# A change to a kernel

A Trainium2 kernel in raw Bass. Each change is traced through the code before it is run; then its result is given, and at the end why.

## The inputs

From the reference program:

~~~python
kernel_name = 'mk_seq_preln_d1_jaxref_r8_46ca5b'
_drawn_inputs = setup_inputs
def setup_inputs(seed: int=0):
    np.random.seed(seed)
    _w = jnp.asarray
    def _L0_attn_setup():
        import jax, jax.numpy as jnp
        import numpy as np
        D_MODEL = 128
        N_HEADS = 16
        D_HIDDEN = 512
        BATCH = 2
        N_CTX = 256
        def _split_heads(t, n_heads):
            B, S, D = t.shape
            return t.reshape(B, S, n_heads, D // n_heads).transpose(0, 2, 1, 3)
        key = jax.random.key(seed)
        ks = jax.random.split(key, 4)
        scale = 0.02
        x = jax.random.normal(ks[0], (BATCH, N_CTX, D_MODEL), dtype=jnp.float32)
        Wk = jax.random.normal(ks[1], (D_MODEL, D_MODEL), dtype=jnp.float32) * scale
        bk = jnp.zeros((D_MODEL,), dtype=jnp.float32)
        Wv = jax.random.normal(ks[2], (D_MODEL, D_HIDDEN), dtype=jnp.float32) * scale
        bv = jnp.zeros((D_HIDDEN,), dtype=jnp.float32)
        Wf = jax.random.normal(ks[3], (D_HIDDEN, D_MODEL), dtype=jnp.float32) * scale
        bf = jnp.zeros((D_MODEL,), dtype=jnp.float32)
        return {'x': x, 'Wk': Wk, 'bk': bk, 'Wv': Wv, 'bv': bv, 'Wf': Wf, 'bf': bf}
    _L0_attn_in = _L0_attn_setup()
    def _L0_ffn_setup():
        import jax, jax.numpy as jnp
        import numpy as np
        B, N, DIM = (2, 256, 128)
        HEADS, DIM_HEAD, EXPERTS = (8, 64, 8)
        SCALE = DIM_HEAD ** (-0.5)
        key = jax.random.key(seed)
        ks = jax.random.split(key, 6)
        dim_inner = HEADS * DIM_HEAD
        return {'x': jax.random.normal(ks[0], (B, N, DIM), jnp.float32), 'w_q': jax.random.normal(ks[1], (DIM, dim_inner), jnp.float32) * 0.02, 'w_k': jax.random.normal(ks[2], (DIM, dim_inner), jnp.float32) * 0.02, 'w_gate': jax.random.normal(ks[3], (DIM, HEADS * EXPERTS), jnp.float32) * 0.02, 'value_experts': jax.random.normal(ks[4], (EXPERTS, HEADS, DIM, DIM_HEAD), jnp.float32) * 0.02, 'output_experts': jax.random.normal(ks[5], (EXPERTS, HEADS, DIM_HEAD, DIM), jnp.float32) * 0.02}
    _L0_ffn_in = _L0_ffn_setup()
    _d = {'L0_attn_x': _L0_attn_in['x'], 'L0_attn_Wk': _L0_attn_in['Wk'], 'L0_attn_bk': _L0_attn_in['bk'], 'L0_attn_Wv': _L0_attn_in['Wv'], 'L0_attn_bv': _L0_attn_in['bv'], 'L0_attn_Wf': _L0_attn_in['Wf'], 'L0_attn_bf': _L0_attn_in['bf'], 'L0_ffn_w_q': _L0_ffn_in['w_q'], 'L0_ffn_w_k': _L0_ffn_in['w_k'], 'L0_ffn_w_gate': _L0_ffn_in['w_gate'], 'L0_ffn_value_experts': _L0_ffn_in['value_experts'], 'L0_ffn_output_experts': _L0_ffn_in['output_experts']}
    _x0 = _d['L0_attn_x']
    _d['L0_attn_x'] = jax.random.normal(jax.random.fold_in(jax.random.key(seed), 1), (8, 512, 128), dtype=_x0.dtype)
    del _x0
    return _d
def setup_inputs(seed=0):
    import zlib
    import numpy as np
    out = dict(_drawn_inputs(seed))
    spreads = {'L0_attn_bk': (0.0, 0.8), 'L0_attn_bv': (0.0, 0.738), 'L0_attn_bf': (0.0, 0.1)}
    factors = {'L0_attn_Wk': 8.0,
     'L0_attn_Wv': 8.0,
     'L0_attn_Wf': 5.086,
     'L0_ffn_w_q': 8.0,
     'L0_ffn_w_k': 8.0,
     'L0_ffn_w_gate': 8.0,
     'L0_ffn_value_experts': 8.0,
     'L0_ffn_output_experts': 8.0}
    for name, (base, spread) in spreads.items():
        noise = np.random.default_rng([zlib.crc32(name.encode()), seed]).standard_normal(out[name].shape)
        drawn = base * np.exp(spread * noise) if base else spread * noise
        out[name] = jnp.asarray(drawn.astype(out[name].dtype))
    for name, factor in factors.items():
        out[name] = (out[name] * factor).astype(out[name].dtype)
    return out
~~~

## The kernel

This version passes the check below. Parts that the changes do not touch are left out, as marked.

~~~python
import concourse.bass as bass
from concourse import mybir
from contextlib import ExitStack
from dataclasses import dataclass
F32 = mybir.dt.float32
F32R = mybir.dt.float32r
BF16 = mybir.dt.bfloat16
U32 = mybir.dt.uint32
U8 = mybir.dt.uint8
F8 = mybir.dt.float8e4
ALU = mybir.AluOpType
ACT = mybir.ActivationFunctionType
AX = mybir.AxisListType
B, S, D = 8, 512, 128
P = 128
T = S // P
E = 8
HEADS = {"A": 16, "F": 8}
DV = {"A": 32, "F": 64}
GROUPS = 4
HG = {k: HEADS[k] // GROUPS for k in "AF"}
SPLIT_AT = 2
# ... lines 23 to 28 stand in the diff
DH = D // HEADS["A"]
SLICES = T
PARTS = 3
STACK = PARTS * PARTS * DH
# ... lines 33 to 43 left out
ROWS = slice(0, 64), slice(64, P)
BANK = {("F", "xT", 0): 0, ("F", "gate", 0): 4, ("F", "gmT", 0): 4, ("A", "xT", 0): 7, ("A", "K", 0): 6,
# ... lines 46 to 51 stand in the diff
for u, values in ((4, (12, 14)), (5, (14, 22)), (6, (22, 24)), (7, (24, T * E))):
    FRONT += [("qk", u)] + [("moe1", n) for n in range(*values)]
BANK.update({("F", *step): n % 4 for n, step in enumerate(FRONT)})
NEGATE_AT, TRANSPOSE_AT, COPY_AT = 23, 27, 27
N_MAX = 2 * STAGES * HG["F"]
MAX_AT = {12 + 3 * m // 2: (m,) for m in range(N_MAX)}
def choices(n):
    return sum(e > 0 for t, e in VALUES[:n])
TURN = E + 2
# ... lines 61 to 63 left out
A_UNITS = STAGES * HG["A"]
FIRST_UNITS = 22
# ... lines 66 to 74 stand in the diff
OUTPUTS_F, OUTPUTS_PRE = 8, 6
POOL_UNITS = range(OUTPUTS_F, OUTPUTS_F + OUTPUTS_PRE)
OUTPUTS = {("F", u): [] for u in range(UNITS["F"])}
# ... lines 78 to 91 stand in the diff
    OUTPUTS_LAST["F", (14 + m // 2) if m < E else (18 + 3 * (m - E) // 4)].append(m)
def placed(f):
# ... lines 94 to 98 left out
    def count(self, batch, n):
        return max(self.per * batch + n, 0)
def build(nc, x, wk, bk, wv, bv, wf, bf, wq, wkf, wg, ve, oe, ident, consts, out):
    ctx = ExitStack()
    with ctx:
        def sb(name, shape, dt=F32):
            return ctx.enter_context(nc.sbuf_tensor(name, shape, dt))
        def sem(name, per=1):
# ... lines 107 to 116 left out
        ident_sb = sb("ident_sb", [P, P])
        ident_b = sb("ident_b", [P, P], BF16)
# ... lines 119 to 145 left out
        nm_a = sb("nm_a", [P, 2, 48], BF16)
        nm_f = sb("nm_f", [P, 2, 16])
        mt_a = sb("mt_a", [48, 2, P], BF16)
        mt_f = sb("mt_f", [16, 2, P])
# ... lines 150 to 173 left out
        ps_max = [bank("ps_max0"), bank("ps_max1")]
        ps_exp = [bank("ps_exp0"), bank("ps_exp1")]
# ... lines 176 to 182 stand in the diff
        onesb_d = nc.dram_tensor("onesb_d", (PARTS, 8192), BF16).ap()
        hot_d = nc.dram_tensor("hot_d", (64, S), U8).ap()
# ... lines 185 to 190 left out
            return {"A": sem(name + "A", a), "F": sem(name + "F", f)}
# ... lines 192 to 196 left out
        restacked_a = [sem(f"restacked_a{g}", 16 * RESTACK["A"]) for g in range(GROUPS)]
# ... lines 198 to 200 left out
        max_ready, max_done, den_done, s_ready, exp_done = (
            K2(n, UNITS["A"], UNITS["F"]) for n in ("max_ready", "max_done", "den_done", "s_ready", "exp_done"))
        neg_step = K2("neg_step", GROUPS * STEPS["A"], GROUPS * STEPS["F"])
        neg_ready, t_ready, t_done, ln_done = (K2(n, GROUPS, GROUPS) for n in ("neg_ready", "t_ready", "t_done", "ln_done"))
        mrow = {k: [sem(f"mrow{k}{n}", 2 * 16 * MROWS[k]) for n in range(2)] for k in "AF"}
        causal, pv_done = K2("causal", NST, NST), K2("pv_done", NST, NST)
# ... lines 207 to 218 left out
        moe1_ready, based, chosen, vf = (
            sem("moe1_ready", T * E), sem("based", T), sem("chosen", choices(T * E)), sem("vf", T))
# ... lines 221 to 227 left out
        def _(sp):
            o = gflat
            sp.dma_start(x_sb[:], x[0].rearrange("(t p) d -> p t d", p=P)).then_inc(x_in.sem, 16)
            sp.dma_start(ident_sb[:], ident).then_inc(w_in[0].sem, 16)
# ... lines 232 to 234 left out
            for dst, src in ((raw["wq"], wq), (raw["wkf"], wkf), (raw["wg"], wg),
                             (ve_raw, ve.rearrange("p (e n) -> p e n", n=S))):
                sp.dma_start(dst, src).then_inc(w_in[2].sem, 16)
# ... lines 238 to 262 left out
            def one_rows(f):
                sp.wait_ge(s_ready["A"].sem, s_ready["A"].count(f, UNITS["A"]))
                for dst, src in ((s2q, zeros_d[0:2]), (s2k, ones_d)):
                    for odd in range(2):
                        r = X_ROWS[odd]
                        sp.dma_start(dst[r:r + 2].rearrange("p (a b) n -> p b a n", b=2)[:, odd].bitcast(F32),
                                     src.rearrange("p (h n) -> p h n", n=S)[:, 0:4]).then_inc(restacked.sem, 16)
# ... lines 270 to 284 left out
            def maxima_rows(k, b, g):
                sp.wait_ge(t_done[k].sem, t_done[k].count(b, g + 1))
                if k == "A":
                    for m in range(PARTS):
                        dst, src = qs[STACK + m:STACK + m + 1, 4 * g:4 * g + 4], mt_a[16 * m:16 * m + 16, g % 2]
                        sp.dma_start(dst.rearrange("o h (t n) -> o (h t) n", n=P), src).then_inc(mrow[k][g % 2].sem, 16)
                else:
                    for odd in range(2):
                        r = X_ROWS[odd]
                        sp.dma_start(s2q[r:r + 2, 2 * g + odd].bitcast(F32).rearrange("m (t n) -> m t n", n=P),
                                     mt_f[8 * odd:8 * odd + 8, g % 2]).then_inc(mrow[k][g % 2].sem, 16)
# ... lines 296 to 327 left out
            def layer_f(f):
# ... lines 329 to 340 left out
                for g in range(GROUPS):
                    sp.wait_ge(s_ready["F"].sem, s_ready["F"].count(f, (g + 1) * STAGES * HG["F"]))
# ... lines 343 to 374 left out
        def _(pe):
# ... lines 376 to 381 left out
            def free(k, name, n, drained):
                i = BANK[(k, name, n)]
                if banks[i] is not None:
                    tally, *count = banks[i]
                    pe.wait_ge(tally.sem, tally.count(*count))
                banks[i] = drained
                return ps_m[i]
            def transposed(k, b):
                dst = free(k, "xT", 0, (xl_done[k], b, 1))
                for t in range(T):
                    pe.wait_ge(ln_xn[k].sem, ln_xn[k].count(b, t + 1))
                    last = nc.tensor.transpose(dst[:, t * P:t * P + P], xn[k][:, t, :], ident_sb[:])
                last.then_inc(xt_ready[k].sem, 1)
            def keys_a(a):
                pe.wait_ge(xl_done["A"].sem, xl_done["A"].count(a, 1))
                dst = free("A", "K", 0, (kf, a, 1))
                mm3(dst[:], wk_h[:], wk_l[:], xh[:], xl[:]).then_inc(k_ready.sem, 1)
            def value_a(a, t):
                if a > 0 and t == 0:
                    pe.wait_ge(sums_out["F"].sem, sums_out["F"].count(a - 1, 3))
                elif a > 0 and t == 1:
                    pe.wait_ge(exp_done["F"].sem, exp_done["F"].count(a - 1, UNITS["F"]))
                dst = free("A", "V", t, (va, a, t + 1))
                r = slice(t * P, t * P + P)
                mm3(dst[:], xh[:, r], xl[:, r], wv_h[:], wv_l[:]).then_inc(v_ready.sem, 1)
            def project_f(f):
                pe.wait_ge(xl_done["F"].sem, xl_done["F"].count(f, 1))
                dst = free("F", "gate", 0, (gate_exp, f, 1))
# ... lines 410 to 413 left out
                for kind, u in FRONT:
# ... lines 415 to 421 left out
                    dst = free("F", "qk", u, (qk_lo, f, u + 1))
# ... lines 423 to 425 left out
            def expert_value(f, n):
                if True:
                    t, e = VALUES[n]
                    r = slice(t * P, t * P + P)
                    dst = free("F", "moe1", n, (based, f, t + 1) if e == 0 else (chosen, f, choices(n + 1)))
                    mm3(dst[:], xh[:, r], xl[:, r], ve_h[:, e], ve_l[:, e]).then_inc(moe1_ready.sem, 1)
                    if n == TRANSPOSE_AT:
                        maxima_transposed("F", f, 0)
                    if n == NEXT_X_AT and f + 1 < B:
                        transposed("A", f + 1)
                    for u in MAX_AT.get(n, ()):
                        if u == 0:
                            pe.wait_ge(restacked.sem, restacked.count(f, 16 * RESTACK["F"]))
                        g, m = divmod(u, STAGES * HG["F"])
# ... lines 440 to 447 left out
            def gates_transposed(f):
                dst = free("F", "gmT", 0, (gmt_done, f, 1))
                pe.wait_ge(gt_ready.sem, gt_ready.count(f, 1))
                for t in range(T):
                    last = nc.tensor.transpose(dst[:].bitcast(BF16)[0:64, t * P:t * P + P], hot_b[:, t, :], ident_b[:])
# ... lines 453 to 465 left out
            def max_unit(k, b, g, n):
                j, part_ = n // STAGES, n % STAGES
                h, u = g * HG[k] + j, g * STAGES * HG[k] + n
                if u >= 2:
                    pe.wait_ge(max_done[k].sem, max_done[k].count(b, u - 1))
                elif k == "A":
                    if max_done["F"].count(b, 0):
                        pe.wait_ge(max_done["F"].sem, max_done["F"].count(b, 0))
# ... lines 474 to 477 left out
                dst = ps_max[u % 2]
                if part_ == 0:
                    last = score(k, dst[:], h, (Q[k], tile(3)), (KK[k], slice(0, S)), False)
                elif part_ == 1:
                    score(k, dst[:, 0:256], h, (Q[k], tile(1)), (KK[k], tile(0, 2)), False)
                    n0 = P if k == "A" else 2 * P
                    last = score(k, dst[:, 256:256 + n0], h, (Q[k], tile(0)), (KK[k], slice(0, n0)), False)
                else:
# ... lines 486 to 508 stand in the diff
                elif s == 1:
                    last = score(k, dst[:, 0:384], h, (KK[k], tile(1)), (Q[k], tile(1, 3)), True)
                else:
                    score(k, dst[:, 256:512], h, (KK[k], tile(2)), (Q[k], tile(2, 2)), True)
                    n0 = P if k == "A" else 2 * P
                    last = score(k, dst[:, 256 - n0:256], h, (KK[k], tile(3)), (Q[k], slice(S - n0, S)), True)
                last.then_inc(s_ready[k].sem, 1)
            def weigh(k, b, n):
                g, s, w = n // STAGES, n % STAGES, DV[k]
                pe.wait_ge(causal[k].sem, causal[k].count(b, n + 1))
                if s == 0:
                    if g >= 2:
                        if sums_out[k].count(b, g - 1):
                            pe.wait_ge(sums_out[k].sem, sums_out[k].count(b, g - 1))
                    elif k == "A":
                        if sums_out["F"].count(b - 1, g + GROUPS - 1):
                            pe.wait_ge(sums_out["F"].sem, sums_out["F"].count(b - 1, g + GROUPS - 1))
                    elif g == 0:
                        pe.wait_ge(sums_out["A"].sem, sums_out["A"].count(b, GROUPS - 1))
                        if b + 1 < B:
                            pe.wait_ge(kf.sem, kf.count(b + 1, 1))
                    else:
                        pe.wait_ge(gelu_done.sem, gelu_done.count(b, 1 + T))
                        if b + 1 < B:
                            pe.wait_ge(q_r.sem, q_r.count(b + 1, 1))
                            pe.wait_ge(xl_done["A"].sem, xl_done["A"].count(b + 1, 1))
                blocks = {0: [(0, 0, 0, S)], 1: [(1, 1, 0, 384)], 2: [(2, 2, P, 384), (3, 3, 0, P)]}[s]
                for kt, qt, c0, c1 in blocks:
                    for j in range(HG[k]):
                        h = g * HG[k] + j
                        last = mm(ps_o[g % 2][j * w:j * w + w, qt * P:S], val[:, kt, h * w:h * w + w],
                                  pt[:, (n % 2) * 4 + j, c0:c1], start=kt == 0, stop=kt == 3)
                last.then_inc(pv_done[k].sem, 1)
            def idle_product(columns):
                mm(ps_m[BANK["F", "acc", 0]][:, 0:columns], ident_sb[:],
                   wf_sb[:].rearrange("p g d -> p (g d)")[:, 0:columns], start=True, stop=True)
            def product(f, u):
# ... lines 546 to 548 left out
                if u == 0:
                    free("F", "acc", 0, (acc_copied, f, 1))
# ... lines 551 to 554 left out
                mm(ps_m[1][:], oe_sb[:, u], chosen_o(f, u), start=u == 0, stop=u == T * E - 1).then_inc(at_used.sem, 1)
# ... lines 556 to 559 left out
            def outputs_end(f):
                dst = free("F", "out", 0, (y_done, f, 1))
                pe.wait_ge(acc_copied.sem, acc_copied.count(f, 1))
                for t in range(T):
                    last = nc.tensor.transpose(dst[:, t * P:t * P + P], at[:, 0, t * P:t * P + P], ident_sb[:])
                last.then_inc(out_ready.sem, 1)
            def rows_arrived(a, g):
                pe.wait_ge(mrow["A"][g % 2].sem, mrow["A"][g % 2].count(a, 16 * MROWS["A"] * (g // 2 + 1)))
# ... lines 568 to 574 stand in the diff
                    if a > 0 and VALUE_AT.get(n):
# ... lines 576 to 583 stand in the diff
                    elif a == 0:
                        idle_product(IDLE)
                    if a == 0 and g == 1 and m == n_units // 2 - 1:
                        maxima_transposed("A", a, 0)
                for g in range(GROUPS):
                    if g > 0:
                        rows_arrived(a, g)
                    for s in range(STAGES):
# ... lines 592 to 599 stand in the diff
                                max_unit("A", a, 3, LATE[u])
                            if OUTPUTS.get(("A", u)):
                                outputs(a - 1, "A", u)
                            elif u in PRODUCTS_AT:
# ... lines 604 to 611 stand in the diff
                for g in range(GROUPS):
                    if g + 2 < GROUPS:
                        stacks_made(f, g + 2)
                    pe.wait_ge(mrow["F"][g % 2].sem, mrow["F"][g % 2].count(f, 16 * MROWS["F"] * (g // 2 + 1)))
                    for s in range(STAGES):
                        n = g * STAGES + s
                        for j in range(HG["F"]):
                            u = n * HG["F"] + j
                            score_unit("F", f, g, s, j)
                            if g + 2 < GROUPS:
                                max_unit("F", f, g + 2, s * HG["F"] + j)
                            outputs(f, "F", u)
                            if f + 1 < B and u == PREP["K"]:
                                keys_a(f + 1)
                            if f + 1 < B:
                                for first in FIRST.get(u, ()):
                                    g_a, m = divmod(first, A_UNITS)
                                    if m == 0:
                                        pe.wait_ge(restacked_a[g_a].sem, restacked_a[g_a].count(f + 1, 16 * RESTACK["A"]))
                                    max_unit("A", f + 1, g_a, m)
                                if u == TRANSPOSE_A:
                                    maxima_transposed("A", f + 1, 0)
                            if s == 1 and j == 0 and g + 1 < GROUPS:
                                maxima_transposed("F", f, g + 1)
                        if n == 1:
                            pe.wait_ge(vf.sem, vf.count(f, T))
# ... lines 638 to 645 stand in the diff
                weigh("F", f, NST - 1)
            def project_back(a, groups):
                if groups[0] == 0:
                    pe.wait_ge(exp_done["A"].sem, exp_done["A"].count(a, UNITS["A"]))
                    free("A", "W", 0, (x1_done, a, 1))
                dst = ps_m[BANK["A", "W", 0]]
                for g in groups:
                    for t in range(T):
                        if g == 0 and t == 0:
                            pe.wait_ge(gelu_done.sem, gelu_done.count(a, 1))
                        elif g == GROUPS - 1:
# ... lines 657 to 661 left out
            def turn(a):
                f, first = a - 1, T * E - TURN
# ... lines 664 to 675 left out
            for t in range(T):
                value_a(0, t)
# ... lines 678 to 696 left out
        def _(act):
            copy = lambda dst, src: nc.scalar.activation(dst, src, ACT.Copy)
            def x_high(k, b):
                act.wait_ge(xt_ready[k].sem, xt_ready[k].count(b, 1))
                copy(xh[:], ps_m[BANK[(k, "xT", 0)]][:]).then_inc(xh_done[k].sem, 1)
            def q_part0(a):
                act.wait_ge(xt_ready["A"].sem, xt_ready["A"].count(a, 1))
                copy(part(0), ps_m[BANK[("A", "xT", 0)]][:]).then_inc(q1.sem, 1)
            def q_part1(a):
                act.wait_ge(q_r.sem, q_r.count(a, 1))
                copy(part(1), rest).then_inc(q2.sem, 1)
            def k_part0(a):
                act.wait_ge(k_ready.sem, k_ready.count(a, 1))
                act.wait_ge(q3.sem, q3.count(a, 1))
                nc.scalar.activation(rest, ps_m[BANK[("A", "K", 0)]][:], ACT.Identity,
                                     bias=bk_sb[:, 0:1]).then_inc(kf.sem, 1)
                act.wait_ge(kf.sem, kf.count(a, 1))
                copy(part(3), rest).then_inc(k1.sem, 1)
            def k_part1(a):
                act.wait_ge(k_r.sem, k_r.count(a, 1))
# ... lines 717 to 729 stand in the diff
                    act.wait_ge(at_done.sem, at_done.count(f - 1, by_vector((p + 1) * E)))
                    act.wait_ge(at_pool.sem, at_pool.count(f, 0))
# ... lines 732 to 735 left out
            def sums(k, b, g):
                act.wait_ge(pv_done[k].sem, pv_done[k].count(b, (g + 1) * STAGES))
                copy(osb[:, g], ps_o[g % 2][:]).then_inc(sums_out[k].sem, 1)
            def denominators(k, b, g, n):
                j, part_ = n // STAGES, n % STAGES
                u = g * STAGES * HG[k] + n
# ... lines 742 to 747 left out
            def logs(k, b, g):
                c = 4 * HG[k]
                act.wait_ge(den_done[k].sem, den_done[k].count(b, (g + 1) * STAGES * HG[k]))
                if g >= 2:
                    act.wait_ge(neg_step[k].sem, neg_step[k].count(b, STEPS[k] * (g - 2) + 1))
                elif k == "A":
                    if neg_step["F"].count(b - 1, STEPS["F"] * (g + 2) + 1):
                        act.wait_ge(neg_step["F"].sem, neg_step["F"].count(b - 1, STEPS["F"] * (g + 2) + 1))
                else:
                    act.wait_ge(neg_step["A"].sem, neg_step["A"].count(b, STEPS["A"] * (g + 2) + 1))
                nc.scalar.activation(lnd[:, g % 2, 0:c], den[:, g % 2, 0:c], ACT.Ln).then_inc(ln_done[k].sem, 1)
            def prepare(a, u):
                if u == PREP["q1"]:
                    q_part1(a)
                elif u == PREP["k0"]:
                    k_part0(a)
                elif u == PREP["k1"]:
# ... lines 765 to 771 left out
            def values_a(a):
                for t in range(1, T, 2):
                    act.wait_ge(v_ready.sem, v_ready.count(a, t + 1))
                    copy(val[:, t], ps_m[BANK[("A", "V", t)]][:]).then_inc(vb.sem, 1)
            def weights(k, b, n, j):
                u, s = n * HG[k] + j, n % STAGES
                if j == 0:
                    if n >= 2:
                        act.wait_ge(pv_done[k].sem, pv_done[k].count(b, n - 1))
                    elif k == "A":
                        if pv_done["F"].count(b, 0):
                            act.wait_ge(pv_done["F"].sem, pv_done["F"].count(b, 0))
                    else:
                        act.wait_ge(pv_done["A"].sem, pv_done["A"].count(b, NST))
                act.wait_ge(s_ready[k].sem, s_ready[k].count(b, u + 1))
                c0, c1 = ((0, S), (0, 384), (P, S))[s]
                nc.scalar.activation(pt[:, (n % 2) * 4 + j, 0:c1 - c0], score_bank(k, u)[:, c0:c1],
                                     ACT.Exp).then_inc(exp_done[k].sem, 1)
            def attention(k, b):
# ... lines 791 to 798 stand in the diff
                    if m == n_units - 1:
                        logs(k, b, g)
# ... lines 801 to 810 left out
                for g in range(GROUPS):
                    for s in range(STAGES):
# ... lines 813 to 819 stand in the diff
                            if k == "A":
                                if u - 1 in LATE:
                                    denominators("A", b, 3, LATE[u - 1])
                                    if LATE[u - 1] == A_UNITS - 1:
                                        logs("A", b, 3)
                            elif m > 0 and g + 2 < GROUPS:
                                denominators(k, b, g + 2, m - 1)
                            elif m == 0 and 1 <= g and g + 1 < GROUPS:
                                denominators(k, b, g + 1, n_units - 1)
                                logs(k, b, g + 1)
                            if k == "F" and b + 1 < B:
                                firsts(b + 1, u - 1)
                            if k == "A" and s == 1 and j == 0 and g + 1 < GROUPS:
                                maxima(k, b, g + 1)
                            if k == "F":
                                if b + 1 < B:
                                    prepare(b + 1, u)
                                for p in HOTS_AT.get(u, ()):
                                    repeat_hots(b, p)
                        if k == "F" and s == 0 and g > 0:
                            sums(k, b, g - 1)
                if k == "F":
                    if b + 1 < B:
                        firsts(b + 1, NST * HG[k] - 1)
                        maxima("A", b + 1, 0)
            def turn(a):
                g = GROUPS - 1
                act.wait_ge(sums_out["A"].sem, sums_out["A"].count(a, g))
                nc.scalar.activation(osb[:, 0:g], osb[:, 0:g], ACT.Gelu).then_inc(gelu_done.sem, 1)
                act.wait_ge(pv_done["A"].sem, pv_done["A"].count(a, NST))
# ... lines 850 to 859 left out
            def experts(f):
                act.wait_ge(gate_ready.sem, gate_ready.count(f, 1))
                nc.scalar.activation(g_s, ps_m[BANK[("F", "gate", 0)]][:, 0:256], ACT.Exp, scale=-1.0
                                     ).then_inc(gate_exp.sem, 1)
                for kind, u in FRONT:
# ... lines 865 to 871 left out
                    nc.scalar.activation(pt[:, 4 * (u // 2 % 2) + 2 * (u % 2)].bitcast(F32R),
                                         ps_m[BANK[("F", "qk", u)]][:], ACT.Copy,
                                         scale=(SCALE, 1.0)[u % 2]).then_inc(qk_hi.sem, 1)
                    if u % 2 == 1:
# ... lines 876 to 878 left out
                        for odd in range(2):
                            copy(s2q[ROWS[odd], 2 * p + odd], qh[ROWS[odd]]).then_inc(s2q_made.sem, 1)
                    for p in {5: (2,), 7: (3,)}.get(u, ()):
                        kl = pt[:, 4 * (p % 2) + 3].bitcast(F32R)
                        act.wait_ge(qk_lo.sem, qk_lo.count(f, 2 * p + 2))
                        for odd in range(2):
                            copy(s2k[ROWS[odd], 2 * p + odd], kl[ROWS[odd]]).then_inc(s2k_made.sem, 1)
            def expert_value(f, n):
                t, e = VALUES[n]
                if e == 0:
                    act.wait_ge(moe1_ready.sem, moe1_ready.count(f, n + 1))
                    copy(val[:, t], ps_m[BANK[("F", "moe1", n)]][:]).then_inc(based.sem, 1)
                for m in MAX_AT.get(n - 1, ()):
                    denominators("F", f, *divmod(m, STAGES * HG["F"]))
                    if m == STAGES * HG["F"] - 1:
                        logs("F", f, 0)
                if n == COPY_AT:
                    maxima("F", f, 0)
                if n == 11:
                    for p in range(2):
                        kl = pt[:, 4 * p + 3].bitcast(F32R)
                        act.wait_ge(qk_lo.sem, qk_lo.count(f, 2 * p + 2))
                        for odd in range(2):
                            copy(s2k[ROWS[odd], 2 * p + odd], kl[ROWS[odd]]).then_inc(s2k_made.sem, 1)
# ... lines 903 to 905 left out
                    nc.scalar.activation(gmt[:].bitcast(F8), ps_m[BANK[("F", "gmT", 0)]][:].bitcast(BF16)[0:64, 0:S], ACT.Copy,
# ... lines 907 to 910 left out
            def outputs_end(f):
                act.wait_ge(at_used.sem, at_used.count(f, T * E))
                copy(at[:, 0], ps_m[BANK[("F", "acc", 0)]][:]).then_inc(acc_copied.sem, 1)
            def expert_weights_high():
                act.wait_ge(w_in[2].sem, w_in[2].count(0, 16 * 4))
                for dst, name in ((wq_h, "wq"), (wkf_h, "wkf"), (wg_h, "wg")):
                    copy(dst[:], raw[name]).then_inc(split_hi.sem, 1)
                copy(ve_h[:], ve_raw).then_inc(split_hi.sem, 1)
# ... lines 919 to 930 left out
            copy(wk_h[:], gflat[:, 0:128]).then_inc(split_hi.sem, 1)
            copy(wv_h[:], gflat[:, 128:640]).then_inc(split_hi.sem, 1)
# ... lines 933 to 950 left out
        def _(pool):
# ... lines 952 to 956 left out
                pool.wait_ge(ln_rs["A"].sem, ln_rs["A"].count(f + 1, 1))
                for t in range(T):
                    nc.gpsimd.tensor_scalar(xn["A"][:, t, :], x_sb[:, t, :], mv["A"][:, t, 0:1], rstd["A"][:, t:t + 1],
                                            ALU.subtract, ALU.mult).then_inc(ln_xn["A"].sem, 1)
            def residual(a):
                pool.wait_ge(ln_xn["A"].sem, ln_xn["A"].count(a, T))
# ... lines 963 to 965 left out
                tt(r[:], x_sb[:], xn["A"][:], ALU.add).then_inc(resid.sem, 1)
                pool.wait_ge(resid.sem, resid.count(a, 1))
                tt(r[:], r[:], bf_sb[:].unsqueeze(1).to_broadcast([P, T, D]), ALU.add).then_inc(resid.sem, 1)
            def attention(k, b):
                for n in range(NST):
                    pool.wait_ge(exp_done[k].sem, exp_done[k].count(b, (n + 1) * HG[k]))
# ... lines 972 to 976 left out
            def copy_rows(f, p):
# ... lines 978 to 981 left out
                for n, (dst, src) in enumerate(((s1q, qh), (s1k, kh))):
                    if n == 1:
                        pool.wait_ge(qk_hi.sem, qk_hi.count(f, 2 * p + 2))
                    for odd in range(2):
                        nc.gpsimd.tensor_copy(dst[ROWS[odd], 2 * p + odd], src[ROWS[odd]]).then_inc(rows_copied.sem, 1)
                        pool.wait_ge(rows_copied.sem, rows_copied.count(f, COPIES * p + 2 * n + odd + 1))
            def gated_values(f):
                pool.wait_ge(gate_step.sem, gate_step.count(f, GS))
                for t in range(T):
                    pool.wait_ge(chosen.sem, chosen.count(f, choices((t // 2 + 1) * 2 * E)))
# ... lines 992 to 994 left out
            def chosen_ahead(f):
                pool.wait_ge(s_ready["F"].sem, s_ready["F"].count(f, UNITS["F"]))
# ... lines 997 to 999 left out
                    pool.wait_ge(sums_out["F"].sem, sums_out["F"].count(f, p + 1))
# ... lines 1001 to 1023 left out
        def _(dve):
            v = nc.vector
            def statistics(k, b, src):
                for t in range(T):
                    v.bn_stats(st[k][:, t, :], src[:, t, :]).then_inc(ln_st[k].sem, 1)
# ... lines 1029 to 1042 left out
            def q_rest(a):
                dve.wait_ge(q1.sem, q1.count(a, 1))
                v.tensor_tensor(rest, ps_m[BANK[("A", "xT", 0)]][:], part(0), ALU.subtract).then_inc(q_r.sem, 1)
# ... lines 1046 to 1061 left out
            def value_a(a, t):
                if a > 0 and t == 0:
                    dve.wait_ge(pv_done["F"].sem, pv_done["F"].count(a - 1, NST))
                dve.wait_ge(v_ready.sem, v_ready.count(a, t + 1))
                v.tensor_copy(val[:, t], ps_m[BANK[("A", "V", t)]][:]).then_inc(va.sem, 1)
            def last_sums(f):
                g = GROUPS - 1
                dve.wait_ge(sums_out["F"].sem, sums_out["F"].count(f, g))
                dve.wait_ge(pv_done["F"].sem, pv_done["F"].count(f, NST))
                v.tensor_copy(osb[:, g], ps_o[g % 2][:]).then_inc(sums_out["F"].sem, 1)
            def max_unit(k, b, g, n):
                j, part_ = n // STAGES, n % STAGES
                u = g * STAGES * HG[k] + n
                if u >= JUNK:
                    dve.wait_ge(den_done[k].sem, den_done[k].count(b, u - JUNK + 1))
                elif k == "F":
                    dve.wait_ge(den_done["A"].sem, den_done["A"].count(b, UNITS["A"]))
                elif b > 0:
                    if den_done["F"].count(b, 0):
                        dve.wait_ge(den_done["F"].sem, den_done["F"].count(b, 0))
                dve.wait_ge(max_ready[k].sem, max_ready[k].count(b, u + 1))
                src = ps_max[u % 2]
                for t, c0 in TILES[part_]:
                    w = (t + 1) * P
                    last = v.tensor_tensor_reduce(out=masked[:, u % JUNK, c0:c0 + w], in0=src[:, c0:c0 + w],
# ... lines 1087 to 1089 left out
            def negate(k, b, g):
                c = 4 * HG[k]
                r = nm_r[:, g % 2, 0:c]
                dve.wait_ge(max_done[k].sem, max_done[k].count(b, (g + 1) * STAGES * HG[k]))
                dve.wait_ge(ln_done[k].sem, ln_done[k].count(b, g + 1))
                if t_ready[k].count(b, g - 1):
                    dve.wait_ge(t_ready[k].sem, t_ready[k].count(b, g - 1))
# ... lines 1097 to 1099 left out
                if k == "A":
                    a = [nm_a[:, g % 2, 16 * n:16 * n + 16] for n in range(PARTS)]
# ... lines 1102 to 1108 left out
                else:
                    a = [nm_f[:, g % 2].rearrange("p (j m t) -> p m j t", j=2, m=2)[:, n] for n in range(2)]
# ... lines 1111 to 1117 left out
            def choose(f, u):
# ... lines 1119 to 1121 left out
                elif u in (POOL_UNITS[-1] + 1, POOL_UNITS[-1] + 2) and f + 1 < B:
                    dve.wait_ge(at_used.sem, at_used.count(f, POOL_UNITS[0]))
                elif u < 24:
                    dve.wait_ge(at_used.sem, at_used.count(f, u - 1))
                elif u == 24:
                    dve.wait_ge(s_ready["F"].sem, s_ready["F"].count(f, UNITS["F"]))
# ... lines 1128 to 1131 left out
                    dve.wait_ge(sums_out["F"].sem, sums_out["F"].count(f, p + 1))
# ... lines 1133 to 1138 left out
            def outputs_end(f):
                dve.wait_ge(out_ready.sem, out_ready.count(f, 1))
                v.tensor_tensor(y_sb, ps_m[BANK[("F", "out", 0)]][:],
                                x1[f % 2][:].rearrange("p t d -> p (t d)"), ALU.add).then_inc(y_done.sem, 1)
            def sums(a, g):
                dve.wait_ge(pv_done["A"].sem, pv_done["A"].count(a, (g + 1) * STAGES))
# ... lines 1145 to 1149 left out
                v.tensor_scalar(osb[:, g], ps_o[g % 2][:], bv_sb[:, g:g + 1], None, ALU.add).then_inc(sums_out["A"].sem, 1)
            def attention_a(a):
                for n, (g, m) in enumerate(pre_units(a)):
                    if a > 0 and n in VALUE_AT:
                        value_a(a, VALUE_AT[n])
                    max_unit("A", a, g, m)
                    if a > 0 and n == SUMS_AT:
# ... lines 1157 to 1159 left out
                    elif a == 0 and (g, m) == (1, 2):
                        negate("A", 0, 0)
                for g in range(GROUPS):
                    for s in range(STAGES):
                        for j in range(HG["A"]):
                            u, m = (g * STAGES + s) * HG["A"] + j, s * HG["A"] + j
                            if u in LATE:
                                max_unit("A", a, 3, LATE[u])
                            if a > 0 and ("A", u) in OUTPUTS:
# ... lines 1169 to 1175 stand in the diff
                            if a + 1 < B and u == NEXT_AT:
                                dve.wait_ge(x_in.sem, x_in.count(a + 1, 16))
                                statistics("A", a + 1, x_sb)
            def attention_f(f):
                if f + 1 < B:
                    x_low("A", f + 1)
                for g in range(GROUPS):
                    for s in range(STAGES):
                        for j in range(HG["F"]):
                            u, m = (g * STAGES + s) * HG["F"] + j, s * HG["F"] + j
# ... lines 1186 to 1228 left out
            def experts(f):
# ... lines 1230 to 1235 left out
                for kind, u in FRONT:
# ... lines 1237 to 1242 left out
                    v.scalar_tensor_tensor(out=lo.bitcast(F32R), in0=ps_m[BANK[("F", "qk", u)]][:],
# ... lines 1244 to 1249 left out
            def expert_value(f, n):
                if True:
                    t, e = VALUES[n]
                    if e > 0:
# ... lines 1254 to 1256 left out
                        else:
                            dve.wait_ge(chosen.sem, chosen.count(f, choices(n - 1)))
                        pick = by_head(hot[:, t * 64:t * 64 + 64])[:, :, e:e + 1].to_broadcast([P, 8, 64])
                        v.copy_predicated(val[:, t].rearrange("p (h k) -> p h k", k=64), pick,
                                          ps_m[BANK[("F", "moe1", n)]][:].rearrange("p (h k) -> p h k", k=64)
                                          ).then_inc(chosen.sem, 1)
                    for u in MAX_AT.get(n, ()):
                        g, m = divmod(u, STAGES * HG["F"])
# ... lines 1265 to 1267 left out
            def first_layer(a):
# ... lines 1269 to 1271 left out
                v.tensor_tensor(r, ps_m[BANK[("A", "W", 0)]][:], r, ALU.add).then_inc(x1_done.sem, 1)
# ... lines 1273 to 1280 left out
            v.memset(nm_f[:], 0.0).then_inc(set_v.sem, 1)
# ... lines 1282 to 1288 left out
            v.tensor_copy(ident_b[:], ident_sb[:]).then_inc(set_v.sem, 1)
# ... lines 1290 to 1333 left out
~~~

## The check

Each version is built for the chip and then run in the instruction-level simulator with its race detector on. The run must end, and the outputs must be finite and agree with the reference within bounds. A version can fail by a data race, a semaphore race, a deadlock, NaN or inf, wrong values, a read of memory that it has not written, or a refusal by the build. The simulator fills memory that was never written with NaN and refuses most reads of bytes that still belong to an earlier tile.

## Change 1, to the kernel above

~~~diff
--- before.py
+++ after.py
@@ -23,6 +23,7 @@
 STAGES = 3
 TILES = (((3, 0),), ((1, 0), (0, 256)), ((2, 0),))
 WIDE = 24
+SCORE_BANKS = {"A": 3, "F": 3}
 EXP_LN = "natural_log_exp_and_others"
 UNITS = {k: GROUPS * STAGES * HG[k] for k in "AF"}
 NST = GROUPS * STAGES
@@ -46,6 +47,7 @@
         ("F", "acc", 0): 1, ("F", "out", 0): 5, ("A", "W", 0): 4}
 BANK.update({(k, "T", g): 0 for k in "AF" for g in range(GROUPS)})
 BANK["F", "T", 0] = 6
+BANK["A", "T", 0] = 2
 BANK.update({("A", "V", t): (6, 2, 0, 3)[t] for t in range(T)})
 VALUES = [(2 * p + t, e) for p in range(T // 2) for e in range(E) for t in range(2)]
 FRONT = [("qk", u) for u in range(4)] + [("moe1", n) for n in range(12)]
@@ -66,9 +68,12 @@
 FIRST = {FIRST_AT + n: range(2 * n, 2 * n + 2) for n in range(11)}
 LATE = {2 + 11 * n // 6: n for n in range(A_UNITS)}
 NEGATE_A, TRANSPOSE_A = 21, 23
-SCORES_AT = 10
+SCORES_AT, SCORES_FIRST = 10, 3
+BESIDE = ('A', 'F')
+REUSED = {("A", 33): 3, ("F", 5): 1, ("F", 11): 2, ("F", 17): 3}
 FIRST_IDLE, IDLE = 6, 256
-VALUE_AT = {2: 0, 3: 1, 5: 2, 7: 3}
+AHEAD = 3
+VALUE_AT = {3: 0, 4: 1, 6: 2, 8: 3}
 def pre_units(a):
     first = 0 if a == 0 else FIRST_UNITS
     return [divmod(u, A_UNITS) for u in range(first, 3 * A_UNITS)]
@@ -78,14 +83,14 @@
 OUTPUTS.update({("pre", n): [] for n in range(STAGES * HG["A"])})
 OUTPUTS.update({("A", u): [] for u in range(3 * STAGES * HG["A"])})
 STEPS_AT = [("F", 14 + 5 * m // 4) for m in range(OUTPUTS_F)] + [("pre", n) for n in (2, 5, 8, 11)]
-STEPS_AT += [("A", u) for u in (1, 2, 4, 7, 11, 15, 19, 23, 27, 31)]
+STEPS_AT += [("A", u) for u in (1, 3, 5, 7, 10, 13, 16, 19, 23, 27)]
 for u, step in enumerate(STEPS_AT):
     OUTPUTS[step].append(u)
 PREP = {"q1": 0, "q2": 0, "K": 1, "k0": 1, "k_rest": 2, "k1": 3, "k2": 4}
-PRODUCTS_AT = {35: T * E - TURN - 1, 39: T * E - TURN}
-LAST_AT = {(36 + n if n else 33): T * E - TURN + n for n in range(TURN)}
+PRODUCTS_AT = {31: T * E - TURN - 1, 39: T * E - TURN}
+LAST_AT = {(35 + n if n else 31): T * E - TURN + n for n in range(TURN)}
 NEXT_AT, NEXT_X_AT = 44, 28
-SUMS_AT = 8
+SUMS_AT = 10
 HOTS_AT = {4: (0,)}
 OUTPUTS_LAST = {("F", u): [] for u in range(UNITS["F"])}
 for m in range(2 * E):
@@ -176,7 +181,13 @@
         ps_o = [bank("ps_o0"), bank("ps_o1")]
         ps_m = [bank("ps_m0"), bank("ps_m1")] + ps_exp + ps_max + ps_o
         def score_bank(k, u):
-            return (ps_exp + ps_max)[u % 4] if k == "A" and u >= WIDE else ps_exp[u % 2]
+            if k == "A" and u >= WIDE:
+                return (ps_exp + ps_max + ps_m[0:1])[(u - WIDE) % 5]
+            return (ps_exp + ps_m[0:1])[u % 3]
+        def transposed_at(k, g):
+            if g == 0 or k not in BESIDE:
+                return ps_m[BANK[(k, "T", g)]], 0
+            return score_bank(k, ((g - 1) * STAGES + 1) * HG[k]), 384
         parts_d = {n: nc.dram_tensor(f"parts_{n}", (PARTS, DH, HEADS["A"], S), BF16).ap() for n in "qk"}
         zeros_d = nc.dram_tensor("zeros_d", (4, 4096), F32).ap()
         ones_d = nc.dram_tensor("ones_d", (2, 4096), F32).ap()
@@ -486,23 +497,31 @@
                     last = score(k, dst[:, 0:384], h, (Q[k], tile(2)), (KK[k], tile(0, 3)), False)
                 last.then_inc(max_ready[k].sem, 1)
             def maxima_transposed(k, b, g):
-                dst = free(k, "T", g, (t_done[k], b, g + 1))
+                if g == 0 or k not in BESIDE:
+                    if k == "A" and exp_done["F"].count(b - 1, UNITS["F"] - 2):
+                        pe.wait_ge(exp_done["F"].sem, exp_done["F"].count(b - 1, UNITS["F"] - 2))
+                    free(k, "T", g, (t_done[k], b, g + 1))
+                dst, c = transposed_at(k, g)
                 pe.wait_ge(neg_ready[k].sem, neg_ready[k].count(b, g + 1))
                 if k == "A":
-                    nc.tensor.transpose(dst[:].bitcast(BF16)[0:48, 0:P], nm_a[:, g % 2, :], ident_b[:]
+                    nc.tensor.transpose(dst[:].bitcast(BF16)[0:48, 2 * c:2 * c + P], nm_a[:, g % 2, :], ident_b[:]
                                         ).then_inc(t_ready[k].sem, 1)
                 else:
-                    nc.tensor.transpose(dst[0:16, 0:P], nm_f[:, g % 2, :], ident_sb[:]).then_inc(t_ready[k].sem, 1)
+                    nc.tensor.transpose(dst[0:16, c:c + P], nm_f[:, g % 2, :], ident_sb[:]).then_inc(t_ready[k].sem, 1)
             def score_unit(k, b, g, s, j):
                 u, h = (g * STAGES + s) * HG[k] + j, g * HG[k] + j
                 if k == "A" and u in (WIDE + 2, WIDE + 3):
                     pe.wait_ge(max_done["A"].sem, max_done["A"].count(b, UNITS["A"]))
-                elif u >= 2:
-                    pe.wait_ge(exp_done[k].sem, exp_done[k].count(b, u - 3 if k == "A" and u >= WIDE + 4 else u - 1))
+                elif k == "A" and u >= WIDE + 4:
+                    pe.wait_ge(exp_done[k].sem, exp_done[k].count(b, u - 4))
+                elif u >= SCORE_BANKS[k]:
+                    pe.wait_ge(exp_done[k].sem, exp_done[k].count(b, u + 1 - SCORE_BANKS[k]))
                 elif k == "A":
                     pe.wait_ge(va.sem, va.count(b, T))
                 else:
-                    pe.wait_ge(chosen.sem, chosen.count(b, choices(T * E - 1 + u)))
+                    pe.wait_ge(chosen.sem, chosen.count(b, choices(min(T * E - 1 + u, T * E))))
+                if (k, u) in REUSED:
+                    pe.wait_ge(t_done[k].sem, t_done[k].count(b, REUSED[k, u] + 1))
                 dst = score_bank(k, u)
                 if s == 0:
                     last = score(k, dst[:], h, (KK[k], tile(0)), (Q[k], slice(0, S)), True)
@@ -568,7 +587,7 @@
             def attention_a(a):
                 n_units = STAGES * HG["A"]
                 for n, (g, m) in enumerate(pre_units(a)):
-                    if a > 0 and n < 2:
+                    if a > 0 and n < AHEAD:
                         continue
                     if m == 0:
                         pe.wait_ge(restacked_a[g].sem, restacked_a[g].count(a, 16 * RESTACK["A"]))
@@ -576,8 +595,8 @@
                         value_a(a, VALUE_AT[n])
                     if g == 2 and m == SCORES_AT:
                         rows_arrived(a, 0)
-                        score_unit("A", a, 0, 0, 0)
-                        score_unit("A", a, 0, 0, 1)
+                        for j in range(SCORES_FIRST):
+                            score_unit("A", a, 0, 0, j)
                     max_unit("A", a, g, m)
                     if a > 0 and g == 2:
                         outputs(a - 1, "pre", m)
@@ -592,8 +611,10 @@
                         n = g * STAGES + s
                         for j in range(HG["A"]):
                             u = n * HG["A"] + j
-                            if u >= 2:
+                            if u >= SCORES_FIRST:
                                 score_unit("A", a, g, s, j)
+                            if j == 0 and n >= 2:
+                                weigh("A", a, n - 2)
                             if u in LATE:
                                 if LATE[u] == 0:
                                     pe.wait_ge(restacked_a[3].sem, restacked_a[3].count(a, 16 * RESTACK["A"]))
@@ -604,8 +625,7 @@
                                 product(a - 1, PRODUCTS_AT[u])
                             if s == 1 and j == 0 and g + 1 < GROUPS:
                                 maxima_transposed("A", a, g + 1)
-                        if n > 0:
-                            weigh("A", a, n - 1)
+                weigh("A", a, NST - 2)
                 product(a - 1, T * E - TURN + 1)
                 weigh("A", a, NST - 1)
             def attention_f(f):
@@ -638,8 +658,9 @@
                         if n > 0:
                             weigh("F", f, n - 1)
                 if f + 1 < B:
-                    value_a(f + 1, 0)
-                    for g, m in pre_units(f + 1)[:2]:
+                    for n, (g, m) in enumerate(pre_units(f + 1)[:AHEAD]):
+                        if n == 2:
+                            value_a(f + 1, 0)
                         if m == 0:
                             pe.wait_ge(restacked_a[g].sem, restacked_a[g].count(f + 1, 16 * RESTACK["A"]))
                         max_unit("A", f + 1, g, m)
@@ -717,13 +738,13 @@
                 copy(part(4), rest).then_inc(k2.sem, 1)
             def maxima(k, b, g):
                 act.wait_ge(t_ready[k].sem, t_ready[k].count(b, g + 1))
-                src = ps_m[BANK[(k, "T", g)]]
+                src, c = transposed_at(k, g)
                 if mrow[k][g % 2].count(b, 16 * MROWS[k] * (g // 2)):
                     act.wait_ge(mrow[k][g % 2].sem, mrow[k][g % 2].count(b, 16 * MROWS[k] * (g // 2)))
                 if k == "A":
-                    copy(mt_a[:, g % 2, :], src[:].bitcast(BF16)[0:48, 0:P]).then_inc(t_done[k].sem, 1)
+                    copy(mt_a[:, g % 2, :], src[:].bitcast(BF16)[0:48, 2 * c:2 * c + P]).then_inc(t_done[k].sem, 1)
                 else:
-                    copy(mt_f[:, g % 2, :], src[0:16, 0:P]).then_inc(t_done[k].sem, 1)
+                    copy(mt_f[:, g % 2, :], src[0:16, c:c + P]).then_inc(t_done[k].sem, 1)
             def repeat_hots(f, p):
                 act.wait_ge(hot_out.sem, hot_out.count(f, 16))
                 if f > 0:
@@ -791,8 +812,8 @@
                 n_units = STAGES * HG[k]
                 for g, m in pre_units(b) if k == "A" else ():
                     if g == 2 and m == SCORES_AT:
-                        weights(k, b, 0, 0)
-                        weights(k, b, 0, 1)
+                        for j in range(SCORES_FIRST):
+                            weights(k, b, 0, j)
                     denominators(k, b, g, m)
                     if b == 0 and g == 1 and m == n_units // 2 - 1:
                         maxima(k, b, 0)
@@ -813,7 +834,7 @@
                         n = g * STAGES + s
                         for j in range(HG[k]):
                             u, m = n * HG[k] + j, s * HG[k] + j
-                            if k == "F" or u >= 2:
+                            if k == "F" or u >= SCORES_FIRST:
                                 weights(k, b, n, j)
                             if k == "F" and s == 1 and j == 0 and g + 1 < GROUPS:
                                 maxima(k, b, g + 1)
@@ -1169,7 +1190,7 @@
                                 outputs(a - 1, "A", u)
                             if m == 1 and g + 1 < GROUPS:
                                 negate("A", a, g + 1)
-                            if m == HG["A"] and g > 0:
+                            if m == HG["A"] + 2 and g > 0:
                                 sums(a, g - 1)
                             if a > 0 and u in LAST_AT:
                                 choose(a - 1, LAST_AT[u])
~~~

### Trace

1. The hunks, in order.
 - `SCORE_BANKS = {"A": 3, "F": 3}` is new.
 - `BANK["A","T",0] = 2` moves the group-0 A maxima to ps_exp0.
 - Schedule constants change: `SCORES_FIRST` 3, `BESIDE`, `REUSED`, `AHEAD` 3, `VALUE_AT`, `STEPS_AT`, `PRODUCTS_AT`, `LAST_AT`, `SUMS_AT`.
 - `score_bank` rotates over exp0, exp1, m0; for A from u=24 over exp0, exp1, max0, max1, m0. `transposed_at` puts later transposes at column 384 of a score bank.
 - `maxima_transposed` and `score_unit` get new waits.
 - PE `attention_a`: three units are skipped, three scores run early, and `weigh` lags by two. In `attention_f`, three max units run ahead.
 - ACT `maxima` reads the new place, and its attention runs three early weights.
 - DVE `sums` moves to m == 6.

2. Are A scores kept off unread banks? Units 0, 1, 2 take exp0, exp1, m0 and wait `va.count(b, T)`. V tiles 1, 3, 2 lived in exactly those banks.
 - u=3 waits exp_done 1, so unit 0 is read.
 - u=23 (m0) waits 21, so unit 20 is read.
 - u=24 (exp0) waits 22 (last user 21); u=25 waits 23 (last user 22).
 - u=26 and 27 wait max_done 48.
 - u=28 (m0) waits exp_done 24, covering unit 23; u=29 waits 25, covering unit 24; u=47 (max1) waits 43, covering unit 42.
 
 The rotation holds to the last trip.

3. F scores: u=0 on exp0 waits choices(31), covering moe1 30 (FRONT position 38, bank 2). u=1 on exp1 waits choices(32), covering moe1 31 in bank 3. u=2 on m0 also waits choices(32); moe1 28 is bank 0. `min(..., T * E)` only caps the argument. u=23 waits exp_done 21, and unit 20 was its bank's last user.

4. Bank 0 has users outside the scores, and `free` does not track score use. A's last m0 unit is 43. The next tracked user is F xT, which depends on x1; `project_back` waits exp_done A for all 48 before the W product feeding x1. F's last m0 unit is 23. V tile 2 follows V tile 1 on PE, and `elif a > 0 and t == 1` waits exp_done F 24. Both directions are held.

5. A group-0 transpose in exp0: at a=0, count(-1, 22) is max(-24+22, 0) = 0, so the wait is skipped, and `free` waits for V tile 1. At a>0 it is issued at F u=23 and waits exp_done F 22; F's last exp0 unit is 21, so that is exact. V tile 1 then goes through `free` to t_done. Score 0 follows `rows_arrived(a, 0)`, whose DMA waited on t_done. These bytes are read before being replaced.

6. Places of the later transposes.
 - F: g=1,2,3 give u=2, 8, 14, all u%3 == 2, so m0. Next users are 5, 11, 17, each in `REUSED` with t_done 2, 3, 4.
 - A: g=1 gives u=4 (exp1), g=2 gives u=16 (exp1), g=3 gives u=28 (m0). Only 33 is in `REUSED`.
 
 Are units 7 and 19 missing? 7//4 = 1 and 19//4 = 4, both s=1, which writes `dst[:, 0:384]` only. Units 10 and 22 (s=2) do write columns 384 up; they wait exp_done 8 and 20. ACT issues `maxima` right after weights 4 (or 16) and before weights 5 (or 17), and its queue is strict FIFO; the counts include those later weights. The A transpose bytes survive.

7. The columns: F writes fp32 384:512 on 16 partitions. A writes BF16 768:896, which is fp32 columns 384:448, on 48 partitions. The host unit has s=1 in every case, and its Exp reads `[:, 0:384]`. The reader uses the same `transposed_at` and c. Previous contents at 384 up were read, since the host waited for its bank's last Exp, or, at F u=2, for choices(32), which covers moe1 28. The transpose clears written-bits for the bank, but the host's sums are complete on PE's in-order queue, and the next unit starts a fresh group.

8. Is bank exclusivity kept as well as bytes? Transpose A g=1 follows score 4 and waits only neg_ready; nothing there waits for Exp 4, which reads exp1. Score 7 may likewise write exp1 while ACT copies columns 384:448. The Trainium skill's PSUM page says a TensorE write and a ScalarE read in one bank and quadrant at the same time raise a collision even at disjoint columns. No printed line orders these pairs. Whether the simulator's detector compares bytes or banks is not settled by the printed lines. By bytes every pair is disjoint or ordered; by bank this is a conflict. This stays open as the chief risk.

9. Does the lagged `weigh` lock up? Weights (n, 0) wait pv_done n-1, i.e. weigh n-2. PE issues weigh n-2 after score (n, 0), which needs Exp only up to 4n-3. Unit 4n+3 needs exp_done 4n+1, so weigh n-2 must already be queued, and it is. In the late region waits reach less far. Coverage: the loop gives weigh 0 to 9, then `NST - 2` and `NST - 1`, so all twelve run once.

10. DVE `sums(a, g-1)` at u = 12g+6 waits for weigh 3g-1, issued at PE u = 12g+4: 16, 28, 40 against 18, 30, 42. At DVE u=18 the LATE max unit needs PE u=18, which does not need that sum. Weigh 6 at u=32 needs sums of group 0 (u=18); weigh 9 at u=44 needs group 1 (u=30). No cycle.

11. `AHEAD`: pre units n=0,1,2 are (1,10), (1,11), (2,0). `VALUE_AT[3]` is 0, falsy on PE, and tile 0 is issued before n=2 in `attention_f`. DVE takes tile 0 after max n=2 and waits pv_done F 12, issued after PE's n=2. PE's n=2 waits max_done 23 only, satisfied by DVE's n=0, so that does not close a loop. It also waits restacked_a[2] before weigh F 11; the visible SP pattern waits on s_ready F per group, at most 24, already issued. The DMA lines themselves are left out.

12. Choices and products: `STEPS_AT` has 8+4+10 = 22 entries, units 0 to 21. `LAST_AT` is 31 then 36 to 44, ten entries for 22 to 31. Product 21 at u=31 follows step 27; product 22 at 39 follows choose 22 at 31; choose 23 at 36 waits at_used 22, met by product 21. Product 23 comes after the loop. The body of `outputs` is left out.

13. Early weights 0, 1, 2 on ACT match the PE's three scores at (2,10). The later skips `u >= SCORES_FIRST` match on both engines, so s_ready and exp_done keep 48 increments a batch.

14. Weighing: byte ordering, counts and progress all hold in the printed lines. The riskiest new access is the transpose at column 384 beside a score still being read. Its bytes are closed by `dst[:, 0:384]`, by `REUSED`, and by ACT's order before units 10 and 22. The only fault in view is the shared bank of step 8, a data race if the detector works by bank. The forecast is a pass, with that as the main doubt.

Verdict before the run: it passes the check (chance of passing: 64 in 100).

### Result

The version failed with a data race.

~~~text
PsumBankConflict: PSUM bank conflict (core 0): Activation READ(ps_exp1) and the earlier PE WRITE(ps_exp1) both use PSUM bank 3, partitions 0-31, and nothing orders them: the earlier instruction is PE instruction #121 and engine Activation is only synchronized with PE instructions through #120.
Prior Instruction I-1268 :  PE Matmult wait:S[neg_readyA]>=2 out=[dt.bfloat16@ps_exp1_set+768:[[1024, 48], [1, 128]]] in=[dt.bfloat16@ident_b_set:[[128, 128], [1, 128]], dt.bfloat16@nm_a_set+48:[[96, 128], [1, 48]]] start_tensor_calc=True stop_tensor_calc=True is_transpose=True tile_size=(128, 64) tile_position=(0, 0)  update:S[t_readyA]++1
Current Instruction I-8469 : ACT Activation wait:S[s_readyA]>=5 out=[dt.float32@pt_set+2048:[[4096, 128], [1, 384]]] in=[dt.float32@ps_exp1_set:[[512, 128], [1, 384]], 0, 1, 0] func=ActivationFunctionType.Exp  update:S[exp_doneA]++1
~~~

## Trying a fix

Step 8 found this conflict by bank. PE #121 is the A transpose for g=1, at byte 768 of `ps_exp1`; the Activation is Exp of unit 4, waiting `s_readyA` 5. The transpose needs `exp_done` of its host; units 7 and 19 also need `t_done` 2 and 3. F hosts 2, 8, 14 share the fault.

~~~diff
--- before.py
+++ after.py
@@ -71,5 +71,5 @@
 SCORES_AT, SCORES_FIRST = 10, 3
 BESIDE = ('A', 'F')
-REUSED = {("A", 33): 3, ("F", 5): 1, ("F", 11): 2, ("F", 17): 3}
+REUSED = {("A", 7): 1, ("A", 19): 2, ("A", 33): 3, ("F", 5): 1, ("F", 11): 2, ("F", 17): 3}
 FIRST_IDLE, IDLE = 6, 256
 AHEAD = 3
@@ -502,4 +502,6 @@
                         pe.wait_ge(exp_done["F"].sem, exp_done["F"].count(b - 1, UNITS["F"] - 2))
                     free(k, "T", g, (t_done[k], b, g + 1))
+                else:
+                    pe.wait_ge(exp_done[k].sem, exp_done[k].count(b, ((g - 1) * STAGES + 1) * HG[k] + 1))
                 dst, c = transposed_at(k, g)
                 pe.wait_ge(neg_ready[k].sem, neg_ready[k].count(b, g + 1))
~~~

Each later transpose now follows its host's Exp, and each next score in that bank follows the copy. The new risk is a cycle. For A, Exp 16 and 28 need weigh 2 and 5, and for F, Exp 8 and 14 need the same two; all are queued on PE before the transpose. ACT's copy comes straight after the host's Exp. The main doubt is a second fault in later batches, which the early stop hid, or one in left-out lines. Chance of passing: 75 in 100.

The patched version passed the check.

The pass bears out the bank conflict. The patch cures it by adding order, giving up the overlap of a later transpose, and the PE work queued behind it, with its host's Exp. The `REUSED` entries and the wait for F were not tested alone, and the patched version was not run on a chip. Two slips: "at byte 768" is BF16 element 768, byte 1536 (`2 * c`); "straight after the host's Exp" fails at A's u=4, where `denominators`, whose waits stand in left-out lines, comes between.

## Why change 1 failed

The rule is one of bank and 32-partition quadrant, not bytes, and the Trainium skill's PSUM page states it. Before the change, later transposes went to `ps_m[0]`, which no score used, so they met no Exp. That page reports the pairing raising `PSUM_COLLISION` on trn2 at disjoint columns too, with mostly wrong data for the reader, so on a chip the Exp could read wrong values; this kernel was not run there.

The trace in hindsight. Step 8 found the exact pair: "Transpose A g=1 follows score 4 and waits only neg_ready; nothing there waits for Exp 4". It cited the rule, then left the matter open because the detector might compare bytes. Step 14 turned that into a pass. A bank pair that nothing orders was reason enough to forecast a failure.

Steps 6 and 7 asked only whether bytes survive. The columns are disjoint, but that does not answer the bank question. Step 6 also says that ACT issues `maxima` "right after weights 4". `LATE` has 3, so `denominators` runs between them; the copy still comes before weights 5.

Step 8's second pair, score 7 writing `ps_exp1` beside the copy, is a fault by the same rule, though the message does not name it: u=7 waited `exp_done` 5, and the copy comes after that Exp. In the patched version units 7 and 19 wait for `t_done`. For F, `REUSED` already ordered the later scores, but not the transposes beside u=2, 8, 14.

To carry over. When a TensorE write is placed in unused columns of a PSUM bank that ScalarE or VectorE also accesses, check by bank and 32-partition quadrant that waits order the two, directly or through other waits, both for the access already pending and for the next write after the new copy. Disjoint columns do not close it.
